# A change to a kernel

A Trainium2 kernel in Tile. Each change is traced through the code before it is run; then its result is given, and at the end why.

## The reference

~~~python
import numpy as np
import jax
import jax.numpy as jnp
def _softmax(x, axis=-1):
    return jax.nn.softmax(x, axis=axis)
def _gelu(x):
    return jax.nn.gelu(x, approximate=True)
def _silu(x):
    return jax.nn.silu(x)
def _sigmoid(x):
    return jax.nn.sigmoid(x)
def _layernorm(x, axis=-1, eps=1e-05):
    m = jnp.mean(x, axis=axis, keepdims=True)
    v = jnp.var(x, axis=axis, keepdims=True)
    return (x - m) / jnp.sqrt(v + eps)
def _scatter_add(tgt, idx, src, axis=0):
    return tgt.at[idx].add(src)
def _segment_sum(src, seg, n):
    return jax.ops.segment_sum(src, seg, n)
kernel_name = 'mk_gnn_preln_d1_gnn_r8_3d1fe4'
def setup_inputs(seed: int=0):
    np.random.seed(seed)
    _w = jnp.asarray
    def _rec_inputs():
        import jax
        import jax.numpy as jnp
        _gk = jax.random.key(seed)
        x = -0.0002117 + 1 * jax.random.normal(jax.random.fold_in(_gk, 1), (12500, 256), jnp.float32)
        src = jax.random.randint(jax.random.fold_in(_gk, 2), (200000,), 0, 12500, jnp.int32)
        dst = jax.random.randint(jax.random.fold_in(_gk, 3), (200000,), 0, 12500, jnp.int32)
        _o = jnp.argsort(dst, stable=True)
        src = src[_o]
        dst = dst[_o]
        return (x, src, dst)
    x, src, dst = _rec_inputs()
    def _L0_gnn_setup():
        import jax, jax.numpy as jnp
        import numpy as np
        N = 12500
        D = 256
        E = 37500
        BN_EPS = 1e-05
        def _batchnorm(x, gamma, beta):
            mean = jnp.mean(x, axis=0)
            var = jnp.var(x, axis=0)
            return (x - mean) * jax.lax.rsqrt(var + BN_EPS) * gamma + beta
        key = jax.random.key(seed)
        ks = jax.random.split(key, 8)
        h = jax.random.normal(ks[0], (N, D), dtype=jnp.float32)
        edge_index = jax.random.randint(ks[1], (2, E), 0, N, dtype=jnp.int64)
        W1 = jax.random.normal(ks[2], (D, 2 * D), dtype=jnp.float32) / np.sqrt(D)
        b1 = jnp.zeros((2 * D,), dtype=jnp.float32)
        g1 = jnp.ones((2 * D,), dtype=jnp.float32)
        bt1 = jnp.zeros((2 * D,), dtype=jnp.float32)
        W2 = jax.random.normal(ks[3], (2 * D, D), dtype=jnp.float32) / np.sqrt(2 * D)
        b2 = jnp.zeros((D,), dtype=jnp.float32)
        g2 = jnp.ones((D,), dtype=jnp.float32)
        bt2 = jnp.zeros((D,), dtype=jnp.float32)
        eps_gin = jnp.zeros((), dtype=jnp.float32)
        return {'h': h, 'edge_index': edge_index, 'W1': W1, 'b1': b1, 'g1': g1, 'bt1': bt1, 'W2': W2, 'b2': b2, 'g2': g2, 'bt2': bt2, 'eps_gin': eps_gin}
    _L0_gnn_all = _L0_gnn_setup()
    _L0_gnn_in = {k: v for k, v in _L0_gnn_all.items() if k in ('W1', 'b1', 'g1', 'bt1', 'W2', 'b2', 'g2', 'bt2', 'eps_gin')}
    del _L0_gnn_all
    return {'x': x, 'src': src, 'dst': dst, 'L0_gnn_W1': _L0_gnn_in['W1'], 'L0_gnn_b1': _L0_gnn_in['b1'], 'L0_gnn_g1': _L0_gnn_in['g1'], 'L0_gnn_bt1': _L0_gnn_in['bt1'], 'L0_gnn_W2': _L0_gnn_in['W2'], 'L0_gnn_b2': _L0_gnn_in['b2'], 'L0_gnn_g2': _L0_gnn_in['g2'], 'L0_gnn_bt2': _L0_gnn_in['bt2'], 'L0_gnn_eps_gin': _L0_gnn_in['eps_gin']}
def reference(x, src, dst, L0_gnn_W1, L0_gnn_b1, L0_gnn_g1, L0_gnn_bt1, L0_gnn_W2, L0_gnn_b2, L0_gnn_g2, L0_gnn_bt2, L0_gnn_eps_gin):
    import jax
    import jax.numpy as jnp
    def _L0_gnn_ref(h, edge_index, W1, b1, g1, bt1, W2, b2, g2, bt2, eps_gin):
        import jax, jax.numpy as jnp
        import numpy as np
        N = 12500
        D = 256
        E = 37500
        BN_EPS = 1e-05
        def _batchnorm(x, gamma, beta):
            mean = jnp.mean(x, axis=0)
            var = jnp.var(x, axis=0)
            return (x - mean) * jax.lax.rsqrt(var + BN_EPS) * gamma + beta
        src, dst = (edge_index[0], edge_index[1])
        agg = jax.ops.segment_sum(h[src], dst, num_segments=N)
        z = (1.0 + eps_gin) * h + agg
        t = jnp.dot(z, W1) + b1
        t = jax.nn.relu(_batchnorm(t, g1, bt1))
        conv_out = jnp.dot(t, W2) + b2
        out = jax.nn.relu(_batchnorm(conv_out + h, g2, bt2))
        return out
    edge_index = jnp.stack([src, dst])
    h = jnp.maximum(_layernorm(x, axis=-1), 0.0)
    x = x + _L0_gnn_ref(h, edge_index, L0_gnn_W1, L0_gnn_b1, L0_gnn_g1, L0_gnn_bt1, L0_gnn_W2, L0_gnn_b2, L0_gnn_g2, L0_gnn_bt2, L0_gnn_eps_gin)
    return x
_drawn_inputs = setup_inputs
def setup_inputs(seed=0):
    import zlib
    import numpy as np
    out = dict(_drawn_inputs(seed))
    spreads = {'L0_gnn_b1': (0.0, 0.8),
     'L0_gnn_g1': (1.0, 0.2),
     'L0_gnn_bt1': (0.0, 0.302),
     'L0_gnn_b2': (0.0, 0.8),
     'L0_gnn_g2': (1.0, 0.2),
     'L0_gnn_bt2': (0.0, 0.1)}
    factors = {}
    for name, (base, spread) in spreads.items():
        noise = np.random.default_rng([zlib.crc32(name.encode()), seed]).standard_normal(out[name].shape)
        drawn = base * np.exp(spread * noise) if base else spread * noise
        out[name] = jnp.asarray(drawn.astype(out[name].dtype))
    for name, factor in factors.items():
        out[name] = (out[name] * factor).astype(out[name].dtype)
    return out
~~~

## The kernel

This version passes the check below. Parts that the changes do not touch are left out, as marked.

~~~python
import functools
from contextlib import ExitStack
import concourse.bass as bass
import concourse.tile as tile
from concourse import mybir
from concourse._compat import with_exitstack
F32 = mybir.dt.float32
F32R = mybir.dt.float32r
BF16 = mybir.dt.bfloat16
F16 = mybir.dt.float16
I32 = mybir.dt.int32
AF = mybir.ActivationFunctionType
OP = mybir.AluOpType
PSUM = bass.MemoryType.PSUM
DRAM = bass.MemoryType.DRAM
P = 128
R = 4
EPS = 1e-5
GT = 12
MARGIN = 64
AHEAD = 4
LEAD = 30
EARLY = 2
FRONT = 2
RING = 4
LOW = 8
XIN = 1
PAIR_AT, PAIR_EVERY, PAIRS_, FINAL = 41, 9, 11, 124
COUNTED = tuple(PAIR_AT + PAIR_EVERY * j + r for j in range(PAIRS_ - 1) for r in range(2)) + (FINAL, FINAL + 1)
WINDOWS = 6
# ... lines 31 to 37 stand in the diff
GROUP = 4
GAHEAD = 3
CLOSE = 5
@with_exitstack
def kernel_body(
    ctx: ExitStack,
    tc: tile.TileContext,
    x: bass.AP,
    src: bass.AP,
    dst: bass.AP,
    w1: bass.AP,
    b1: bass.AP,
    g1: bass.AP,
    bt1: bass.AP,
    w2: bass.AP,
    b2: bass.AP,
    g2: bass.AP,
    bt2: bass.AP,
    eps_gin: bass.AP,
    out: bass.AP,
):
    nc = tc.nc
    N, D = x.shape
    E = src.shape[0]
    H = w1.shape[1]
    DC = D // P
    HC = H // P
    CH = P * R
    NCH = -(-N // CH)
    assert N % R == 0 and E // P >= LEAD * GT
    chunks = []
    for g in range(NCH):
        rows = min(CH, N - g * CH)
        chunks.append((g * CH, rows // R))
    NTILE = -(-E // P)
    full_tiles = E // P
    left = E - full_tiles * P
    NG = -(-NTILE // GT)
    assert max(LEAD, NCH) < NG - CLOSE
    STEP = -(-N * P * GT // E)
    WIDE = P + 2 * MARGIN
    NBLK = -(-max(NTILE, NG * GT) // P)
    PU = -(-max(NTILE, NG * GT) // NBLK)
    NC = len(COUNTED)
    WT, WD = GT // WINDOWS, P // WINDOWS
    assert len(REACH) == WT and REACH[-1] == (0, WD)
    NB = -(-N // P)
    NQ = -(-NB // BLOCKS)
# ... lines 86 to 95 left out
    h_one = dram.tile([N, D], F32, name="h_one")
    def move(eng, sb, table, g, store):
        n0, w = chunks[g]
        full = w - w % 16
        for p0, p1 in ((0, full), (full, w)):
            if p0 == p1:
                continue
# ... lines 103 to 125 left out
    lands = [
# ... lines 127 to 129 left out
    early = [((0, LOW, a), (LOW, GT, b)) for a, b in lands]
    def slots(ga, t, n=1):
        for lo, hi, tile_ in ga:
            if lo <= t < hi:
                assert t + n <= hi
# ... lines 135 to 157 left out
    with ExitStack() as es:
# ... lines 159 to 164 left out
        assert PU <= P and whole == PU - 1
# ... lines 166 to 317 left out
    def norm(pool, st, mv, count, gamma, beta, bias, tag, upto=1):
# ... lines 319 to 321 left out
        of = pool.tile([P, count], F32, name="of" + tag)
# ... lines 323 to 328 left out
        nc.vector.tensor_sub(of, bias, mean)
        nc.vector.tensor_mul(of, of, sc)
        nc.vector.tensor_add(of, of, beta)
        return sc, of
    def norm_of(to, st, mv, f, gamma, beta, bias, upto):
        sc, of, sd, mean = (t[:, f : f + 1] for t in to)
# ... lines 335 to 337 left out
        nc.vector.tensor_sub(of, bias[:, f : f + 1], mean)
        nc.vector.reciprocal(sc, sd)
        nc.vector.tensor_mul(sc, sc, gamma[:, f : f + 1])
        nc.vector.scalar_tensor_tensor(of, of, sc, beta[:, f : f + 1], op0=OP.mult, op1=OP.add)
# ... lines 342 to 358 left out
            )
    def fast():
        parts = []
        for n0, w in chunks:
            n = w * R
            parts.append([(c, min(P, n - c * P)) for c in range(-(-n // P))])
        def pieces(g):
            whole = sum(rows == P for _, rows in parts[g])
            yield 0, whole, P
            for c, rows in parts[g][whole:]:
                yield c, c + 1, rows
        def carry(eng, sb, table, g, store):
            n0 = chunks[g][0]
            for c0, c1, rows in pieces(g):
                if c0 == c1:
                    continue
                side = table[n0 + c0 * P : n0 + (c1 - 1) * P + rows, :].rearrange("(c p) d -> p c d", p=rows)
                if store:
                    eng.dma_start(side, sb[:rows, c0:c1, :])
                else:
                    eng.dma_start(sb[:rows, c0:c1, :], side)
        with ExitStack() as fs:
            keep = fs.enter_context(tc.tile_pool(name="keep", bufs=1))
            norm1 = [keep.tile([P, HC], F32, name=name) for name in ("sc1", "of1", "sd1", "mean1")]
            sc1, of1 = norm1[:2]
            four_of = lambda t, at: t[:, at : at + R, :].rearrange("p a b -> p (a b)").rearrange(
                "p (d n) -> p d n", d=DC
            )
            pair0 = [four_of(lands[k][1], 0) for k in range(EARLY)] + [four_of(lands[1][0], at) for at in (0, R)]
            h_cols = dram.tile([NCH, P, DC, CH], F32, name="h_cols")
            t_tab = dram.tile([NCH, P, HC, CH], F32, name="t_tab")
            h_two = dram.tile([NB * P, 2 * D], F16, name="h_two")
            with ExitStack() as es:
                rows_pool = es.enter_context(tc.tile_pool(name="rows", bufs=RING))
                side_pool = es.enter_context(tc.tile_pool(name="side", bufs=1))
                sel = es.enter_context(tc.tile_pool(name="sel", bufs=2))
                zcp = es.enter_context(tc.tile_pool(name="zc", bufs=4))
                tsp = es.enter_context(tc.tile_pool(name="ts", bufs=3))
                ps_i = es.enter_context(tc.tile_pool(name="ps_i", bufs=1, space=PSUM))
                ps_s = es.enter_context(tc.tile_pool(name="ps_s", bufs=2, space=PSUM))
                ps_z = es.enter_context(tc.tile_pool(name="ps_z", bufs=2, space=PSUM))
                ps_t = es.enter_context(tc.tile_pool(name="ps_t2", bufs=2, space=PSUM))
                ps_u = es.enter_context(tc.tile_pool(name="ps_u", bufs=1, space=PSUM))
                es.enter_context(tc.manual_schedule())
                def as_two(v):
                    n = v.shape[1]
# ... lines 405 to 411 stand in the diff
                    lead[1][:, R * k : R * (k + 1), :].rearrange("p c d -> p (c d)").rearrange("p (d n) -> p d n", d=DC)
# ... lines 413 to 419 stand in the diff
                col, start = near_pe[:, : BLOCKS * WD], near_pe[:, CH - NG :]
                assert WIDE <= CH - NG and BLOCKS * WD <= 2 * WIDE
                nc.vector.tensor_copy(start, base)
                nc.vector.tensor_copy(col[:, :WIDE], col_i)
                row = keep.tile([P, 1], F32, name="row")
                nc.vector.tensor_copy(row, row_i)
                relative(dstT, start)
                nc.vector.tensor_scalar(shift, shift, row, None, op0=OP.add)
                nc.vector.tensor_scalar(
                    col[:, WIDE:], col[:, : BLOCKS * WD - WIDE], float(WIDE), None, op0=OP.add
                )
                hots = sel.tile([P, FRONT + 2, GT * P], F32, name="oh", bufs=1)
                hot_turns = []
                def next_hot():
                    k = len(hot_turns) % (FRONT + 2)
                    hot_turns.append(k)
                    half = GT * P // 2
                    side = hots[:, FRONT + k // 2, k % 2 * half : (k % 2 + 1) * half]
                    return side.bitcast(F16)
                moments, scaled = {}, {}
                def look(v, pairs, tag, k):
                    n = 2 * pairs
                    st = sel.tile([P, n, 3], F32, name="st" + tag, bufs=3)
                    waited = tag == "g" and wait_for(k, nc.vector)
                    for c in reversed(range(0, n, 2)):
                        two = slots(v, c, 2)
                        reader = nc.vector.bn_stats(
                            st[:, c : c + 2, :].rearrange("p c s -> p (c s)"),
                            two.rearrange("p c d -> p d c"),
                        )
                        if waited:
                            behind(k, reader)
                            waited = False
                    moments[tag, k] = st
                def root(tag, k):
                    st = moments[tag, k]
                    sd = sel.tile([P, st.shape[1]], F32, name="sd" + tag, bufs=3)
                    nc.scalar.activation(sd, st[:, :, 2], AF.Sqrt, bias=epst, scale=1.0 / D)
                    moments[tag, k] = st, sd
                def scale(tag, k):
                    st, sd = moments.pop((tag, k))
                    n = st.shape[1]
                    rs = sel.tile([P, n], F32, name="rs" + tag, bufs=3)
                    nc.vector.reciprocal(rs, sd)
                    nb = sel.tile([P, n], F32, name="nb" + tag, bufs=3)
                    nc.vector.scalar_tensor_tensor(nb, st[:, :, 1], -1.0, rs, op0=OP.mult, op1=OP.mult)
# ... lines 466 to 536 left out
                def place_of(i):
                    return i % (AHEAD + 1) if i < LEAD else AHEAD + 1 + rank[i] % RING
                def gather(i):
                    t0, n = groups[i]
                    k = i % (AHEAD + 1)
                    if i >= LEAD:
                        ga = ((0, GT, as_two(rows_pool.tile([P, GT, D], F32, name="gt"))),)
                    elif k < EARLY:
                        ga = early[k]
                    else:
                        ga = ((0, GT, singles[k - EARLY]),)
                    for t in reversed(range(t0, t0 + n)):
                        rows = left if t == full_tiles else P
                        fetch = nc.gpsimd.indirect_dma_start(
                            out=slot(ga, t - t0)[:rows], out_offset=None, in_=x if i < LEAD else h_two,
# ... lines 552 to 555 left out
                            tc.add_to_no_dep_group(f"rows{i}", fetch.ins)
                            fetch.then_inc(inside if t > t0 else landing[place_of(i)], 16)
                    if i < NG - 2:
                        uses[place_of(i)] += 1
                        arrival[i] = landing[place_of(i)], 16 * uses[place_of(i)]
                    gathered[i] = ga
                def wait_for(i, eng):
                    if i in arrival:
                        eng.wait_ge(*arrival.pop(i))
                        return True
                def behind(i, reader):
                    tc.declare_no_dep(reader.ins, group=f"rows{i}", reason="its engine waits for the group's semaphore")
                    tc.declare_fence(reader.ins, group=f"rows{i}")
                def span(i):
                    return STEP * i - MARGIN, STEP * i - MARGIN + WIDE
                def width(i):
                    return min(WIDE, N - span(i)[0])
                def reach(i):
                    lo, hi = span(i)
                    return range(max(lo, 0) // CH, -(-min(hi, N) // CH))
                own, wides = [], []
                def next_wide():
                    wides.append(len(wides) % 3)
                    if wides[-1] == 2:
                        return own[1].rearrange("p d w -> p (d w)")
                    return ps_t.tile([P, CH], F32, name="ph")
                zc, ohs, summed, zss, ats, placed, slices = {}, {}, {}, {}, {}, {}, {}
                def z_load(c):
                    n = chunks[c][1] * R
                    zc[c] = zcp.tile([P, DC, CH], F32, name="zc")
                    nc.sync.dma_start(zc[c][:, :, :n], h_cols[c, :, :, :n])
                def z_scale(c):
                    n = chunks[c][1] * R
                    nc.scalar.activation(zc[c][:, :, :n], zc[c][:, :, :n], AF.Copy, scale=gin1)
                def edges(i):
                    if i in COUNTED:
                        return
                    t0, n = groups[i]
                    ohs[i] = hots[:, i % (FRONT + 2), :] if i < LEAD else next_hot()
                    ohs[i] = ohs[i].rearrange("p (t c) -> p t c", c=P)
                    oh = ohs[i][:, :n, :]
                    nc.vector.tensor_tensor(
                        oh,
                        col[:, :P].unsqueeze(1).to_broadcast([P, n, P]),
                        dstT[:, t0 : t0 + n].unsqueeze(2).to_broadcast([P, n, P]),
                        op=OP.is_equal,
# ... lines 602 to 608 stand in the diff
                    if not halves:
                        pair = ps_s.tile([P, 2, D], F32, name="ps")
                        halves.extend((pair[:, 1, :], pair[:, 0, :]))
                    return halves.pop()
                def sums(i, among=()):
                    if i in COUNTED:
                        for _, work in among:
                            work()
                        return
                    t0, n = groups[i]
                    ga, oh = gathered.pop(i), ohs.pop(i)
                    waited = wait_for(i, nc.tensor)
                    ps = sum_place(i)
                    order = list(reversed(range(n)))
                    at, whole_, spent_ = {}, sum(cost for cost, _ in among), 0.0
                    for cost, work in among:
                        at.setdefault(int((spent_ + cost / 2) / whole_ * n), []).append(work)
                        spent_ += cost
                    for k, j in enumerate(order):
                        for work in at.get(k, ()):
                            work()
                        rows = left if t0 + j == full_tiles else P
                        lhsT, rhs = oh[:rows, j, :], slot(ga, j)[:rows]
                        sides = [rhs] if i < LEAD else [rhs[:, :D], rhs[:, D:]]
                        for side in sides:
                            part = nc.tensor.matmul(
                                ps, lhsT=lhsT, rhs=side, start=(j == order[0] and side is sides[0]),
                                stop=(j == order[-1] and side is sides[-1]),
                            )
                            if waited:
                                behind(i, part)
                                waited = False
                    summed[i] = ps
                def edges_at(i):
                    t0, n = groups[i]
                    w = width(i)
                    off = sel.tile([P, 1], F32, name="off")
                    nc.vector.tensor_sub(off, shift[:, i : i + 1], row)
                    to = sel.tile([P, GT], F32, name="to")
                    nc.vector.tensor_scalar(to[:, :n], dstT[:, t0 : t0 + n], off, None, op0=OP.add)
                    ohs[i] = []
                    per = GT * P // w
                    for k in range(0, n, per):
                        m = min(per, n - k)
                        oh = next_hot()[:, : m * w].rearrange("p (t c) -> p t c", c=w)
                        nc.vector.tensor_tensor(
# ... lines 655 to 679 left out
                def hold(i):
# ... lines 681 to 688 left out
                    copy = nc.vector.tensor_copy if i >= LEAD else nc.scalar.copy
# ... lines 690 to 695 left out
                def spots(i):
                    ats[i] = sel.tile([P, WIDE], F32, name="at", bufs=3)
                    n = width(i)
                    nc.vector.tensor_scalar(
                        ats[i][:, :n], col[:, :n], shift[:, i : i + 1], 1.0 if i < LEAD else 1.0 / GAIN,
# ... lines 701 to 712 left out
                def add(i):
                    lo, hi = span(i)
                    pz = placed.pop(i)
                    for c in reach(i):
                        a, b = max(lo, c * CH, 0), min(hi, (c + 1) * CH, N)
                        side = zc[c][:, :, a - c * CH : b - c * CH]
                        if isinstance(pz, list):
# ... lines 720 to 724 left out
                            continue
# ... lines 726 to 738 left out
                        )
                    slices[c, f] = keep_t(c, f, ph, nc.scalar.copy, nc.scalar) if out else ph
                    if f == HC - 1:
                        del zc[c]
                def take(c, f, out=False):
                    n = chunks[c][1] * R
                    ph = slices.pop((c, f))
                    nc.vector.bn_stats(st1[:, f, c, :], ph[:, :n])
                    if not out:
                        keep_t(c, f, ph, nc.scalar.copy, nc.scalar)
                def keep_t(c, f, ph, copy, eng):
                    n = chunks[c][1] * R
                    ts = tsp.tile([P, CH], F32, name="ts")
                    copy(ts[:, :n], ph[:, :n])
                    eng.dma_start(t_tab[c, :, f, :n], ts[:, :n])
                    return ts
                def finish(c):
                    n = chunks[c][1] * R
                    for f in range(HC):
                        slice_of(c, f)
                    for f in range(HC):
                        nc.vector.bn_stats(st1[:, f, c, :], slices[c, f][:, :n])
                        norm_of(norm1, st1, mv1, f, g1c, bt1c, b1c, c)
                        relu_of(pair0[f // DC], f)
                    for part in (2, 3):
                        for k in range(DC):
                            relu_of(pair0[part], part % 2 * DC + k)
                    for f in range(HC):
                        keep_t(c, f, slices.pop((c, f)), nc.vector.tensor_copy, nc.sync)
                def bytes_of(tile_, c0, c1):
                    return tile_[:, c0:c1, :].rearrange("p c d -> p (c d)")
                def half_of(v):
                    return v.bitcast(BF16)
                def halves_of(tile_, *sizes):
                    v, at, got = tile_.rearrange("p c d -> p (c d)"), 0, []
                    for n in sizes:
                        got.append(v[:, at : at + n // 2])
                        at += n // 2
                    return got
                parts_of, BMARK = [], 0
                for lo, hi in REACH:
                    parts_of.append((BMARK, BLOCKS * (hi - lo)))
                    BMARK += BLOCKS * (hi - lo)
                COUNT, AMARK, ROWS = BLOCKS * P, GT * P, PIECE * 2 * D
                spare = hots[:, :FRONT, :]
                places_ = [halves_of(more[k], COUNT, COUNT, BMARK) for k in range(2)]
# ... lines 785 to 794 stand in the diff
                    half_of(v).rearrange("p (t m) -> p t m", m=P) for v in halves_of(more[2], *[AMARK] * 4) + [last_a]
                ]
                node_places = [as_two(v[1]) for v in lands] + [as_two(last_rows.rearrange("p (c d) -> p c d", d=D))]
                assert PIECE == GT - LOW and BLOCKS % PIECE == 0
                offsets = sel.tile([P, NQ], F32, name="offsets", bufs=1)
                row_key = sel.tile([P, 2, PAIRS_, GT], F32, name="row_key", bufs=1)
                h_blocks = h_two.rearrange("(b a) d -> b a d", a=NB)
                NW, NPIECE = 2 * WINDOWS, -(-NB // PIECE)
                PHASES, PER = PAIRS_ * NQ, BLOCKS // PIECE
                totals, keys = [], {}
                def blocks(q):
                    return min(BLOCKS, NB - q * BLOCKS)
                def piece(p):
                    return range(p * PIECE, min(NB, (p + 1) * PIECE))
                def pieces_of(s):
                    return [p for p in range(NPIECE) if p // PER == s % NQ]
                def phase(s):
                    counting = [("count", s + 1, n) for n in range(NW)] if s + 1 < PHASES else []
                    weighing = [("weigh", s, a) for p in pieces_of(s) for a in piece(p)]
                    while s and s % NQ == 0 and NW - len(counting) < 3:
                        yield counting.pop(0)
                    for k, one in enumerate(weighing):
                        while counting and (NW - len(counting)) * (len(weighing) - PIECE) <= k * NW:
                            yield counting.pop(0)
                        yield one
                    assert not counting
                def price(unit):
                    return 0.29 if unit[0] == "count" else 0.43
                plan = {i: [] for i in range(BEGIN - 1, NG)}
                opening = [("count", 0, n) for n in range(NW)]
                plan[BEGIN + 1] = opening
                steps, ended, done = [i for i in range(BEGIN + 2, FINAL + 4) if i not in COUNTED], {}, 0
                for j in range(PAIRS_):
                    until = -(-len(steps) * (j + 1) // PAIRS_)
                    part, done = steps[done:until], until
                    units = [unit for s in range(j * NQ, (j + 1) * NQ) for unit in phase(s)]
                    total, spent = sum(map(price, units)), 0.0
                    for unit in units:
                        plan[part[int(spent / total * len(part) + 1e-6)]].append(unit)
                        spent += price(unit)
                    ended[j] = part[-1]
                    assert ended[j] < COUNTED[2 * j] or j == PAIRS_ - 1
                    assert j < 1 or ended[j] >= COUNTED[2 * j - 1] + 3
                first_use, last_use = {}, {}
                for i in sorted(plan):
                    for kind, s, n in plan[i]:
                        if kind == "count":
                            j, r = s // NQ, n // WINDOWS
                            for mark_ in (("a", 2 * s + r), ("b", j * NW + n)):
                                first_use.setdefault(mark_, i)
                                last_use[mark_] = i
                to_mark = list(first_use)
                marking = {}
                for i in sorted(plan):
                    marking[i], room = [], MARKS
                    for kind, n in list(to_mark):
                        of, cost = (a_marks, GT * P) if kind == "a" else (b_marks, BMARK + 200)
                        before = last_use.get((kind, n - len(of)), 0)
                        assert before < first_use[kind, n] and (before + 1 < i or i < first_use[kind, n])
                        due = first_use[kind, n] <= i + 1
                        if before < i and (room >= cost or due):
                            marking[i].append((kind, n))
                            to_mark.remove((kind, n))
                            room -= cost
                assert not to_mark
                def prepare():
                    block, part = (
                        bytes_of(more[k], 0, 2)[:, : NC * GT].rearrange("p (r g t) -> p r g t", r=2, t=GT) for k in range(2)
                    )
                    nc.vector.tensor_scalar(offsets, col[:, :NQ], float(P), None, op0=OP.mult)
                    for r in range(2):
                        for js, of_pairs in tiles_of(srcT, r):
                            nc.vector.tensor_copy(block[:, r, js], of_pairs)
                    for to, v, n in ((row_key, block, NB), (part, block, BLOCKS)):
                        nc.vector.tensor_scalar(to, v, 1.0 / n, 0.5 / n - 0.5, op0=OP.mult, op1=OP.add)
                        nc.vector.tensor_scalar(to, to, BIG, None, op0=OP.add)
                        nc.vector.tensor_scalar(to, to, BIG, None, op0=OP.subtract)
                        nc.vector.scalar_tensor_tensor(block, to, float(-n), block, op0=OP.mult, op1=OP.add)
                    nc.vector.scalar_tensor_tensor(row_key, part, float(P), row_key, op0=OP.mult, op1=OP.add)
                    nc.vector.scalar_tensor_tensor(inner, block, float(WD), inner, op0=OP.mult, op1=OP.add)
                    for r in range(2):
                        for q in range(2):
                            nc.vector.memset(counts[r][q][:, :, WINDOWS * WD :], 0.0)
                    totals[:] = [None, ps_s.tile([P, 2, D], F32, name="ps").rearrange("p s d -> p (s d)")]
                    for n in range(len(node_places)):
                        load(n)
                def load(k):
                    if k < PAIRS_ * NPIECE:
                        p = k % NPIECE
                        a, n = p * PIECE, len(piece(p))
                        nc.sync.dma_start(node_places[k % len(node_places)][:, :n, :], h_blocks[:, a : a + n, :])
                def mark(kind, n):
                    if kind == "a":
                        s, r = n // 2, n % 2
                        j, q = s // NQ, s % NQ
                        if q == 0:
                            keys[r] = sel.tile([P, NQ, GT], F32, name="keys", bufs=4)
                            nc.vector.tensor_tensor(
                                keys[r], row_key[:, r, j, :].unsqueeze(1).to_broadcast([P, NQ, GT]),
                                offsets.unsqueeze(2).to_broadcast([P, NQ, GT]), op=OP.subtract,
                            )
                        nc.vector.tensor_tensor(
                            a_marks[n % len(a_marks)], col[:, :P].unsqueeze(1).to_broadcast([P, GT, P]),
                            keys[r][:, q, :].unsqueeze(2).to_broadcast([P, GT, P]), op=OP.is_equal,
                        )
                        return
                    j, r, w = n // NW, n % NW // WINDOWS, n % WINDOWS
                    for t, ((lo, hi), (at, size)) in enumerate(zip(REACH, parts_of)):
                        nc.vector.tensor_tensor(
                            b_marks[n % len(b_marks)][:, at : at + size].rearrange("p (a d) -> p a d", d=hi - lo),
                            col.rearrange("p (a d) -> p a d", d=WD)[:, :, : hi - lo],
                            inner[:, r, j, w * WT + t : w * WT + t + 1].unsqueeze(2).to_broadcast([P, BLOCKS, hi - lo]),
                            op=OP.is_equal,
                        )
                def count(s, n):
                    j, q, r, w = s // NQ, s % NQ, n // WINDOWS, n % WINDOWS
                    wide = blocks(q) * WD
                    a_mark, b_mark = a_marks[(2 * s + r) % len(a_marks)], b_marks[(j * NW + n) % len(b_marks)]
                    ph = next_wide()
                    for t in reversed(range(WT)):
                        (lo, hi), (at, _) = REACH[t], parts_of[t]
                        nc.tensor.matmul(
                            ph[:, :wide].rearrange("p (a d) -> p a d", d=WD)[:, :, lo:hi],
                            lhsT=a_mark[:, w * WT + t, :], rhs=b_mark[:, at : at + blocks(q) * (hi - lo)],
                            start=(t == WT - 1), stop=(t == 0),
                        )
                    nc.scalar.copy(
                        counts[r][s % 2][:, : blocks(q), w * WD : (w + 1) * WD],
                        ph[:, :wide].rearrange("p (a d) -> p a d", d=WD),
                    )
                def weigh(s, a):
                    p, at = a // PIECE, a % PIECE
                    if a == 0:
                        totals[0] = ps_u.tile([P, CH], F32, name="ph")
                    k = s // NQ * NPIECE + p
                    rows = node_places[k % len(node_places)]
                    for r in range(2):
                        nc.tensor.matmul(
                            totals[r], lhsT=counts[r][s % 2][:, a % BLOCKS, :], rhs=rows[:, at, :],
                            start=(a == 0), stop=(a == NB - 1),
                        )
                    if a == piece(p)[-1]:
                        load(k + len(node_places))
                def works_of(kind, s, n):
                    return price((kind,)), functools.partial(count if kind == "count" else weigh, s, n)
# ... lines 940 to 947 left out
                for i in range(FRONT):
# ... lines 949 to 957 left out
                for c in range(NCH):
# ... lines 959 to 961 left out
                    assert c + 1 < k <= first(c) + 4 and c < LEAD - AHEAD
                added = whole = kept = 0
                for i in range(NG - CLOSE):
# ... lines 965 to 969 left out
                    if i + 1 < LEAD:
# ... lines 971 to 973 left out
                    def take_and_add(added):
                        for c, f in taken:
                            take(c, f, i > BEGIN)
# ... lines 977 to 980 left out
                    if i >= BEGIN:
                        added = take_and_add(added)
                    if i == BEGIN:
                        own += [ps_z.tile([P, DC, WIDE], F32, name="pz2") for _ in range(2)]
                    edges(i + FRONT)
                    if i >= 2:
                        spots(i - 2)
                    hold_pair(i)
                    while kept <= (i - 2 if kept < LEAD else i - 1):
                        if kept not in COUNTED:
                            hold(kept)
                        kept += 1
                    if 0 < i <= NCH:
                        low_rows(i - 1)
                    if i + 1 < LEAD:
                        relus(gathered[i + 1], GT, gathered[i + 1], "g", i + 1)
                    if i < NCH:
                        h_chunk(i)
                        high(i)
                    if i + 2 < LEAD:
                        look(gathered[i + 2], GT // 2, "g", i + 2)
                        root("g", i + 2)
                    if i + 1 < NCH:
                        look_chunk(i + 1)
                        root("c", i + 1)
                    if i < BEGIN:
                        added = take_and_add(added)
                    if 0 < i <= NCH:
                        turn_out(i - 1)
                    for c in scales.get(i, ()):
                        z_scale(c)
                    def puts():
                        if i >= 3:
                            put(i - 3)
                    while last(whole) < before:
                        queue += [(whole, f) for f in range(HC)]
                        whole += 1
                    taken = queue[:1]
                    queue = queue[1:]
                    def slice_ups():
                        for c, f in taken:
                            slice_of(c, f, i >= LEAD, i >= BEGIN)
                    works = [works_of(*one) for one in plan.get(i, ())]
                    late = len(works) * 2 // 3
                    works = [(1.7, slice_ups)] + works[:late] + [(0.86, puts)] + works[late:]
                    if i < BEGIN:
                        works = [(1.0, puts), (1.0, slice_ups)]
                    if i >= BEGIN:
                        for one in marking[i]:
                            mark(*one)
                    sums(i, works)
                    if i + 1 == BEGIN:
                        prepare()
                        for one in marking[i]:
                            mark(*one)
                    for c in loads.get(i, ()):
                        z_load(c)
                DIRECT, PAIR = NG - 2, (FINAL, FINAL + 1)
                assert added == kept - 3 == FINAL - 2 and PAIR == (NG - CLOSE - 2, NG - CLOSE - 1)
                put(FINAL - 1)
                spots(NG - CLOSE)
                added_set = set(range(added))
                for c in range(2):
                    add(added + c)
                    added_set.add(added + c)
                def place(k):
                    if k < DIRECT:
                        hold(k)
                        put(k)
                    place_rest(k)
                def place_rest(k):
                    add(k)
                    added_set.add(k)
                def put_pair(k):
                    put(k)
                    place_rest(k)
                for i in range(NG - CLOSE, NG + 1):
                    if next_of(i) is not None:
                        gather(next_of(i))
                    for one in marking.get(i, ()):
                        mark(*one)
                    if i + 1 < DIRECT:
                        spots(i + 1)
                    if i + FRONT < DIRECT:
                        edges(i + FRONT)
                    if DIRECT <= i + 1 < NG:
                        edges_at(i + 1)
                    for c in scales.get(i, ()):
                        z_scale(c)
                    if i == NG - 1:
                        assert whole == NCH - 1
                        sums_at(i)
                        merge(st1, mv1, HC, NCH - 1)
                    for c, f in taken:
                        take(c, f, True)
                    if NG - CLOSE < i:
                        place(i - 1)
                    hold_pair(i)
                    while whole < NCH and all(k in added_set for k in range(NG) if whole in reach(k)):
                        queue += [(whole, f) for f in range(HC)]
# ... lines 1081 to 1109 left out
                assert len(added_set) == NG and whole == NCH and not zc and not queue, list(zc)
# ... lines 1111 to 1123 left out
            assert NCH % 2 and all(w == P for _, w in chunks[:-1])
# ... lines 1125 to 1141 left out
            with tc.tile_pool(name="ps_y", bufs=2, space=PSUM, reuse_waits="tile") as ps_y:
# ... lines 1143 to 1174 left out
                places += [lands[k][1] for k in range(EARLY)]
                places += [lands[k][0][:, c : c + R, :] for k in range(EARLY) for c in range(0, LOW, R)]
# ... lines 1177 to 1313 left out
                def relu_out(y, d, eng=nc.scalar):
                    sc, of = sc2[:, d : d + 1], of2[:, d : d + 1]
                    if eng is nc.vector:
                        eng.tensor_scalar(y[:, d, :], y[:, d, :], sc, of, op0=OP.mult, op1=OP.add)
                    else:
                        eng.activation(y[:, d, :], y[:, d, :], AF.Relu, bias=of, scale=sc)
# ... lines 1320 to 1329 left out
                assert not soon
            with tc.tile_pool(name="ps_o", bufs=4, space=PSUM, reuse_waits="tile") as ps_o:
                for place in (*raw(PAIRS - 1)[2:], w2s):
                    x_load(nc.sync, len(xrs) - 1, rows_in(flat(place)))
                assert sorted(xrs) == list(range(NCH))
# ... lines 1335 to 1347 left out
                for k, g in enumerate(order):
# ... lines 1349 to 1357 left out
                    if k == 1:
# ... lines 1359 to 1362 left out
                        continue
                    for c0, c1, rows in pieces(g):
                        if c0 == c1:
                            continue
# ... lines 1367 to 1374 left out
    def general():
        NT = -(-(N + P + 1) // P) * P
        agg = [dram.tile([NT, D], F32, name=f"agg{k}") for k in range(COPIES)]
        with ExitStack() as gs_:
# ... lines 1379 to 1382 left out
            nc.gpsimd.iota(spare_i, pattern=[[0, 1]], base=N, channel_multiplier=1)
# ... lines 1384 to 1386 left out
            if left:
                full = keep.tile([P, 1], F32, name="full")
                nc.vector.memset(full, float(N + P))
# ... lines 1390 to 1392 left out
            with tc.tile_pool(name="gln", bufs=3) as ln, tc.tile_pool(name="zer", bufs=1) as zp:
# ... lines 1394 to 1397 left out
                tail = NT - N
                tp = max(q for q in range(1, P + 1) if tail % q == 0)
                nc.scalar.dma_start(
                    agg[0][N:NT, :].rearrange("(p c) d -> p (c d)", p=tp), zeros[:tp, : tail // tp * D]
# ... lines 1402 to 1417 left out
            with ExitStack() as es:
# ... lines 1419 to 1424 left out
                assert GROUP % COPIES == 0
# ... lines 1426 to 1577 left out
def kernel(**inputs):
# ... lines 1579 to 1585 left out
    for name in _INS:
# ... lines 1587 to 1590 left out
        args.append(nc.dram_tensor(f"in_{name}_dram", a.shape, _mybir.dt.from_np(a.dtype), kind="ExternalInput").ap())
    shape = tuple(inputs["x"].shape)
    args.append(nc.dram_tensor("out_0_dram", shape, _mybir.dt.float32, kind="ExternalOutput").ap())
# ... lines 1594 to 1597 left out
~~~

## The check

Each version is built for the chip and then run in the instruction-level simulator with its race detector on. The run must end, and the outputs must be finite and agree with the reference within bounds. A version can fail by a data race, a semaphore race, a deadlock, NaN or inf, wrong values, a read of memory that it has not written, or a refusal by the build. The simulator fills memory that was never written with NaN and refuses most reads of bytes that still belong to an earlier tile. Tile gives a tile its slot at its first write; tiles of one tag take their slots in the order in which the code first writes them, while other ready work may be reordered; a deadlock over slots is found when the kernel is built.

## Change 1, to the kernel above

~~~diff
--- before.py
+++ after.py
@@ -31,7 +31,7 @@
 REACH = ((0, 13), (0, 21))
 BLOCKS = 20
 PIECE = 4
-BEGIN = 31
+BEGIN = 28
 MARKS = 3600
 GAIN = 2048.0
 COPIES = 2
@@ -405,7 +405,7 @@
                     return v.rearrange("p c d -> p (c d)").bitcast(F16).rearrange("p (c d) -> p c d", c=n)
                 lead = [rows_pool.tile([P, GT, D], F32, name="gt") for _ in range(RING)]
                 more = [side_pool.tile([P, GT, D], F32, name=f"more{k}") for k in range(RING)]
-                singles = [lead[2], more[2], lead[3]]
+                singles = [lead[2], more[3], lead[3]]
                 x_places = [lead[0][:, R * k : R * (k + 1), :] for k in range(3)] + [more[0][:, :R, :]]
                 h_places = [more[0][:, R * k : R * (k + 1), :] for k in (1, 2)] + [lead[1][:, :R, :]]
                 col_places = [
@@ -413,7 +413,7 @@
                     for k in (1, 2)
                 ]
                 two_places = [as_two(more[1][:, R * k : R * (k + 1), :]) for k in range(3)]
-                blank = as_two(more[3])[: NB * P - N, 0, :]
+                blank = as_two(more[2])[: NB * P - N, 0, :]
                 nc.vector.memset(blank, 0.0)
                 nc.sync.dma_start(h_two[N:, :], blank)
                 near_pe = ps_i.tile([P, CH], F32, name="col")
@@ -602,7 +602,7 @@
                     )
                 halves, banks = [], []
                 def sum_place(i):
-                    if i >= LEAD:
+                    if i >= min(LEAD, BEGIN):
                         if not banks:
                             banks.append(ps_s.tile([P, 2, D], F32, name="ps"))
                         return banks[0][:, rank[i] % 2, :]
@@ -785,10 +785,10 @@
                 counts = [
                     [v.bitcast(F16).rearrange("p (a m) -> p a m", m=P) for v in of_r[:2]] for of_r in places_
                 ]
-                b_places = [of_r[2] for of_r in places_] + halves_of(more[3], *[BMARK] * 7)
                 *of_land, total_0, total_1 = halves_of(lands[1][0], *[BMARK] * 4, 2 * D, 2 * D)
                 kept_totals = total_0, total_1
-                b_places += halves_of(lands[0][0], *[BMARK] * 4) + of_land
+                b_places = halves_of(lands[0][0], *[BMARK] * 4) + [of_r[2] for of_r in places_] + of_land
+                b_places += halves_of(more[3], *[BMARK] * 7)
                 last_rows, last_a, *more_b = halves_of(spare, ROWS, AMARK, *[BMARK] * 3)
                 b_marks = [half_of(v) for v in b_places + more_b]
                 a_marks = [
~~~

### Trace

1. Hunks in order.
 - `BEGIN` 31 → 28: moves `own` (ps_z), `prepare`, `plan`, `marking` and the slice route.
 - `singles[1]`: `more[2]` → `more[3]`, the landing buffer of lead groups with i%5 = 3.
 - `blank`: `more[3]` → `more[2]`.
 - `sum_place`: the shared bank starts at `min(LEAD, BEGIN)` = 28 (tag `ps`, ps_s).
 - `b_places` reordered: `lands[0][0]` ×4, `places_` ×2, `of_land` ×4, `more[3]` ×7, then `more_b` ×3.

2. Constants. NTILE = 1563, NG = 131, NCH = 25, NB = 98, NQ = 5, NW = 12, BMARK = 20·13 + 20·21 = 680. LEAD stays 30, so groups 28 and 29 are still float32 lead groups after the counting work begins.

3. Do the build asserts on the plan hold? `steps` covers 30..127 less COUNTED: 98 − 22 = 76. Pair 0 ends at steps[6] = 36 < 41. Pair 1: until 14, ends at 45, and 42 + 3 = 45 holds. Pair 2: until 21, ends at 54 = 51 + 3. Pair 5: until 42, ends at 81 = 78 + 3. Pair 9: until 70, ends at 117 = 114 + 3. The limits are met exactly; this closes.

4. `blank` in `more[2]`: the memset precedes the DMA to `h_two[N:, :]`, and `a_marks` use `more[2]` only from i = 27. Four AMARK halves fill 4·768 = 3072 columns, which is 12·256. Closes.

5. ps_s slots. Does `banks` deadlock behind `totals`? `prepare` calls the totals tile at i = 27, but its first write is a `weigh` at i ≥ 30. Banks is first written by `sums(28)`, so it takes the slot of pair 24/25, whose last hold, `hold(25)`, comes at i = 27. Totals then takes the slot of pair 26/27, held by i = 29. Reuse of a bank half: `hold(28)` at i = 30 stands before `sums(30)`. No cycle. The definition of `rank` is left out, so `rank[28]` cannot be checked.

6. The landing of group 28. 28 % 5 = 3, so `gather(28)` fills `singles[1]` = `more[3]`, and `sums(28)` reads it during iteration 28. Is any mark written into `more[3]` before that? The opening `("count", 0, n)`, n = 0..11, sits in `plan[29]`, so b marks 0..11 have `first_use` 29. At i = 27 the room is 3600: a0 costs 1536, then b0 and b1 cost 880 each, leaving 304. At i = 28 `due = first_use <= i + 1` is true for b2..b11 and a1, so all are marked. In iteration 28 `for one in marking[i]: mark(*one)` comes before `sums(i, works)`.

7. Indices: `b_marks[0..3]` in `lands[0][0]` (group 25, summed), 4..5 in `places_`, 6..9 in `of_land` (group 26, summed), 10 and 11 the first two halves of `more[3]`. They cover float32 columns 0..679, so tiles 0, 1 and part of 2 of group 28. The marks (bf16 zeros and ones) replace source rows before the matmuls of `sums(28)` read them. Nothing printed copies group 28 away first; `relus` works on `gathered[i + 1]` in place. The reordering protects marks 0..9 only.

8. The one-hots. `edges` uses `hots[:, i % (FRONT + 2), :]` for i < LEAD: group 28 is slot 0, written at i = 26, and group 29 is slot 1, written at i = 27. `spare = hots[:, :FRONT, :]` is slots 0 and 1. `last_rows` takes its first ROWS/2 = 1024 columns, i.e. one-hot tiles 0..7 of group 28. `prepare` at the end of i = 27 runs `load(n)` for all three `node_places`, so `load(2)` DMAs `h_two` rows over them before `sums(28)`. With BEGIN = 31 this came at i = 30, after `sums(29)`. The `lhsT` of group 28 then holds fp16 pairs read as float32.

9. Is that an unordered access? `hots` and `more[3]` are ordinary tiles. The no-dependency group printed covers the indirect fetches and the first reader behind their semaphore; the node load, marks and later matmuls keep tracked order: edges, load, sums. The wrong order is the program's own. All bytes had been written, and the buffers are views of live tiles, so no uninitialised or released read follows.

10. Is the damage finite and visible? Relu'd fp16 values near 1 to 4 have high halves about 0x3C00..0x4400, read as float32 about 2^-7 up to hundreds; mark pairs read near 1. No NaN pattern is expected. Up to 8·128 edges get false weights, so the aggregate near group 28 is wrong, and its values enter `st1`, the batch statistics of every row.

11. Other places: `lands[0][1]` and `lands[1][1]` loaded at i = 27 served groups 25 and 26, both summed. `lead[2]` and `lead[3]` for 27 and 29 are untouched by marks.

12. Ranking: the overwritten one-hots of group 28 by `load(2)` come first, then the marks in `more[3]`; both follow from program order on every schedule. The build is expected to go through, the run to end, and the outputs to be finite and wrong.

Verdict before the run: it gives wrong values (chance of passing: 4 in 100).

### Result

The version produced NaN or inf.

~~~text
NonfiniteError: st1_335 has 256 nonfinite elements, 1.3888888888888888%
~~~

## Trying a fix

Steps 8 and 7 found it. The 256 of 18432 elements (1.3888888888888888%) fit two of 24·6 values on 128 partitions, one chunk of `st1`; likely `GAIN`-scaled fp16 pairs overflow when squared. Repair can put `load(2)` and early marks after `sums(28)`, needing no unseen space.

~~~diff
--- before.py
+++ after.py
@@ -877,5 +877,5 @@
                             nc.vector.memset(counts[r][q][:, :, WINDOWS * WD :], 0.0)
                     totals[:] = [None, ps_s.tile([P, 2, D], F32, name="ps").rearrange("p s d -> p (s d)")]
-                    for n in range(len(node_places)):
+                    for n in range(len(node_places) - 1):
                         load(n)
                 def load(k):
@@ -1026,5 +1026,5 @@
                     if i < BEGIN:
                         works = [(1.0, puts), (1.0, slice_ups)]
-                    if i >= BEGIN:
+                    if i >= LEAD:
                         for one in marking[i]:
                             mark(*one)
@@ -1032,4 +1032,7 @@
                     if i + 1 == BEGIN:
                         prepare()
+                    if i == BEGIN:
+                        load(len(node_places) - 1)
+                    if BEGIN - 1 <= i < LEAD:
                         for one in marking[i]:
                             mark(*one)
~~~

Group 28 is summed before its one-hots or rows are overwritten. The opening counts run in iteration 29 and the third node place is first weighed from 30, so both still find their data. Marks of 29 now follow `sums(29)`; the earliest use of those is 30. No space or slot count changes. The risk is a second fault in left-out lines, such as `rank[28]` or `put` around `own`, which the nonfinite statistics hid. Chance of passing: 80 in 100.

The patched version passed the check.

The run confirms the two moves together, not each alone; the patched version was not run on a chip. It cures the fault and gives up some lead of the third node load and of the marks of iterations 28 and 29. Marks outside `more[3]` did not need the later place. The `GAIN` scaling of the stored rows was a guess at left-out lines, named as likely. `rank[28]` and `put` needed no mending.

## Why change 1 failed

A buffer may be refilled only after its last reader in program order. The rule comes from the code: the tracked order keeps the order that is written, and here that order itself was wrong, so a chip would be harmed too (not run). Before the change `BEGIN = 31` protected these lines: `prepare` and the first marks came at i = 30, after `sums(29)`, when no float32 lead group was left to sum.

The size of the damage follows from `spots`, which scales by `1.0 / GAIN` for groups from `LEAD` on, so the stored fp16 rows likely carry a factor 2048. An fp16 value of 2048 is 0x6800; as the upper half of a float32 it reads near 2^81. The sums stay finite, but squaring them in `bn_stats` overflows. The chunk is likely chunk 5, where the span 2624 to 2880 of group 28 lies.

The trace in hindsight. Step 8 found the cause, but step 10 gave the misread values as "up to hundreds" and expected no NaN pattern. It took plain relu'd values from 1 to 4. The printed `1.0 if i < LEAD else 1.0 / GAIN` and `GAIN = 2048.0` point to stored values in the thousands. It also left out that `nc.vector.bn_stats(st1[:, f, c, :], ph[:, :n])` squares what the sums have become after the matmul with the weights. Step 12 inherited the forecast of finite outputs.

The second fault, in step 7, holds on recount: marks 10 and 11 cover columns 0 to 679 of `more[3]` before `sums(28)`. Their bf16 ones read near 1.0, so they alone would likely not explain the message (not run). The patched version writes them after `sums(28)`. The plan counts of step 3 and the room sums of step 6 recount correctly.

To carry over. When a phase that reuses buffers is started earlier, check every prefetch and mark against the last reader of its buffer. When stale bits are read under another dtype, include the stored scale and any later squaring before calling the result finite.
